# A change to a kernel

A Trainium2 kernel in Tile for eight cores. Each change is traced through the code before it is run; then its result is given, and at the end why.

## The inputs

From the reference program:

~~~python
kernel_name = 'mk_vit_tower_d1_tok_img768_r4_1944f4'
~~~

The reference program's inputs, by name, type and shape, before any split over the cores:

~~~text
x: bfloat16 [32, 3, 96, 96]
L0_tok_ln1_g: bfloat16 [768]
L0_tok_ln1_b: bfloat16 [768]
L0_tok_Wl: bfloat16 [768, 192]
L0_tok_bl: bfloat16 [192]
L0_tok_ln2_g: bfloat16 [192]
L0_tok_ln2_b: bfloat16 [192]
L0_attn_W_qkv: bfloat16 [192, 576]
L0_attn_b_qkv: bfloat16 [576]
L0_attn_W_out: bfloat16 [192, 192]
L0_attn_b_out: bfloat16 [192]
L0_ffn_w_router: bfloat16 [192, 8]
L0_ffn_wi: bfloat16 [8, 192, 768]
L0_ffn_wo: bfloat16 [8, 768, 192]
~~~

## The kernel

This version passes the check below.

~~~python
import ml_dtypes
import numpy as np
from concourse import mybir
from concourse.libnrt import PhysicalAddress, get_dma_mask_from_physical, logical_to_physical_core_id
BF = mybir.dt.bfloat16
F32 = mybir.dt.float32
ACT = mybir.ActivationFunctionType
ALU = mybir.AluOpType
AX = mybir.AxisListType
EPS = 1e-5
NEG = -30000.0
def input_shard_spec():
    return {"x": (("core_a", "core_b", "hbm"), None, None, None)}
class Consts:
    def __init__(self):
        self.cols, self.at, self.n = [], {}, 0
    def add(self, name, a):
        full = np.zeros((128, a.shape[1]), np.float32)
        full[: a.shape[0]] = a
        self.at[name] = (self.n, a.shape[0], a.shape[1])
        self.n += a.shape[1]
        self.cols.append(full)
    def array(self):
        return np.concatenate(self.cols, axis=1)
def make_consts():
    c = Consts()
    c.add("ident", np.eye(128))
    a = np.zeros((100, 36))
    pos = np.zeros((100, 72))
    for i in range(2):
        for q in range(36):
            a[64 * i + q, q + 1 :] = NEG
            pos[64 * i + q, 36 * i + q] = 1
    c.add("aneg", a)
    c.add("aneg3", np.concatenate([np.tile(a, (1, 3)), np.zeros((100, 20))], axis=1))
    c.add("pos", pos)
    sel = np.zeros((24, 8, 128))
    for g in range(8):
        for j in range(3):
            sel[3 * g + j, g, 36 * j : 36 * j + 36] = -1
    c.add("sel", sel.reshape(24, 1024))
    o = np.zeros((108, 2, 128))
    for p in range(108):
        j = p // 36
        for par in range(2):
            o[p, par, 48 * par + 16 * j : 48 * par + 16 * j + 16] = 1
    c.add("oblk", o.reshape(108, 256))
    c.add("tri", np.triu(np.ones((72, 72))))
    c.add("trs", np.triu(np.ones((72, 72)), 1))
    c.add("ones", np.ones((128, 96)))
    c.add("iota", np.tile(np.repeat(np.arange(1, 46), 8), (72, 1)))
    return c
def kernel(tc, ins, outs):
    nc = tc.nc
    out = outs[0]
    C = make_consts()
    cdram = nc.inline_tensor(C.array().astype(ml_dtypes.bfloat16), "cbf")
    km = np.zeros((128, 3), np.float32)
    for p in range(112):
        if p % 64 < 48:
            km[p, (p % 64) // 16] = 1
    fdram = nc.inline_tensor(np.concatenate([np.eye(128, dtype=np.float32), km], axis=1), "cf32")
    V, A, G, T, SP = nc.vector, nc.scalar, nc.gpsimd, nc.tensor, nc.sync
    with (
        tc.sbuf_pool(name="w", bufs=1) as wp,
        tc.psum_pool(name="ps", bufs=1) as pp,
    ):
        nbank = [0]
        def bank(i, shape, dt=F32):
            nbank[0] += 1
            return pp.tile(shape, dt, tag=f"b{i}", name=f"ps{nbank[0]}")
        def sb(shape, dt, name):
            return wp.tile(shape, dt, name=name)
        E = mybir.EngineType
        region = tc.manual_schedule(engines={E.PE, E.Activation, E.DVE, E.Pool})
        region.__enter__()
        xt = sb([112, 24, 96], BF, "xt")
        wg = sb([112, 8, 194], BF, "wg")
        fil = sb([128, 512], BF, "fil")
        selt = sb([16, 80], BF, "selt")
        V.memset(selt[:], 0.0)
        V.memset(fil[:].bitcast(F32), 0.0)
        V.memset(xt[32:64].bitcast(F32), 0.0)
        V.memset(wg[32:64].bitcast(F32), 0.0)
        def warm(b, n, cols=512):
            f = bank(b, [128, 512])
            for _ in range(n):
                T.matmul(f[:, 0:cols], fil[:, 0:128], fil[:, 0:cols], start=True, stop=True)
        x = ins["x"]
        Wl = ins["L0_tok_Wl"]
        wl = sb([48, 16, 192], BF, "wl")
        gb = sb([16, 2, 48], BF, "gb")
        wl_src = Wl[:, :].rearrange("(p k c) e -> c p k e", c=3, k=16)
        xv = x[:, :, :, :].rearrange("b c (hp p1) w -> c p1 b hp w", p1=16)
        def ldx(eng, c, b):
            eng.dma_start(out=xt[16 * c : 16 * c + 16, 6 * b : 6 * b + 6, :], in_=xv[c, :, b])
        def ldw(eng, c):
            eng.dma_start(out=wl[16 * c : 16 * c + 16], in_=wl_src[c])
        A.preload_act_table_set("natural_log_exp_and_others")
        G.dma_start(out=gb[:, 0], in_=ins["L0_tok_ln1_g"][:].rearrange("(p k) -> p k", p=16))
        G.affine_select(
            out=selt[:],
            in_=selt[:],
            compare_op=ALU.not_equal,
            fill=1.0,
            base=32,
            pattern=[[-1, 80]],
            channel_multiplier=1,
        )
        for c in range(3):
            ldw(SP, c)
        ldx(G, 0, 0)
        ldx(G, 1, 0)
        G.dma_start(out=gb[:, 1], in_=ins["L0_tok_ln1_b"][:].rearrange("(p k) -> p k", p=16))
        for c, b in ((2, 0), (2, 1), (0, 1), (2, 2), (0, 2), (0, 3), (2, 3)):
            ldx(SP, c, b)
        for c, b in ((1, 1), (1, 2), (1, 3)):
            ldx(G, c, b)
        bl = sb([1, 192], BF, "bl")
        g2 = sb([72, 192], BF, "g2")
        b2 = sb([72, 192], BF, "b2")
        G.dma_start(out=bl[:], in_=ins["L0_tok_bl"][:].rearrange("(o d) -> o d", o=1))
        cb = sb([128, C.n], BF, "cb")
        wr = sb([96, 2, 8], BF, "wr")
        cf = sb([128, 131], F32, "cf")
        wq = sb([97, 2, 576], BF, "wq")
        wo_ = sb([97, 2, 192], BF, "wout")
        SP.dma_start(out=wr[:], in_=ins["L0_ffn_w_router"][:, :].rearrange("(k p) c -> p k c", k=2))
        SP.dma_start(out=wo_[0:96], in_=ins["L0_attn_W_out"][:, :].rearrange("(k p) c -> p k c", k=2))
        SP.dma_start(out=cb[:], in_=cdram[:, :])
        SP.dma_start(out=wq[0:96], in_=ins["L0_attn_W_qkv"][:, :].rearrange("(k p) c -> p k c", k=2))
        SP.dma_start(out=cf[:], in_=fdram[:, :])
        G.dma_start(out=wo_[96:97, 1, :], in_=ins["L0_attn_b_out"][:].rearrange("(o d) -> o d", o=1))
        G.dma_start(out=g2[:], in_=ins["L0_tok_ln2_g"][:].partition_broadcast(72))
        G.dma_start(out=b2[:], in_=ins["L0_tok_ln2_b"][:].partition_broadcast(72))
        G.dma_start(out=wq[96:97, 1, :], in_=ins["L0_attn_b_qkv"][:].rearrange("(o d) -> o d", o=1))
        wi = sb([96, 8, 2, 768], BF, "wi")
        wo = sb([128, 8, 3, 2, 192], BF, "wo")
        for e in range(0, 8, 2):
            SP.dma_start(
                out=wi[:, e : e + 2].rearrange("p e k f -> p (e k) f"),
                in_=ins["L0_ffn_wi"][e : e + 2, :, :].rearrange("e (k p) f -> p (e k) f", k=2),
            )
        for e in range(0, 8, 2):
            SP.dma_start(
                out=wo[:, e : e + 2].rearrange("p e k s d -> p (e k) (s d)"),
                in_=ins["L0_ffn_wo"][e : e + 2, :, :].rearrange("e (k p s) d -> p (e k) (s d)", k=3, s=2),
            )
        def K(name):
            o, r, n = C.at[name]
            return cb[0:r, o : o + n]
        ident = K("ident")
        aneg, aneg3, pos = K("aneg"), K("aneg3"), K("pos")
        sel = K("sel").rearrange("p (g m) -> p g m", g=8)
        oblk = K("oblk").rearrange("p (a b) -> p a b", a=2)
        tri, trs = K("tri"), K("trs")
        o72 = K("ones")[0:72, 0:72]
        iota = K("iota").rearrange("p (c e) -> p c e", e=8)
        identf = cf[:, 0:128]
        kmask = cf[0:128, 128:131]
        eps = sb([128, 1], F32, "eps")
        V.memset(eps[:], EPS)
        on = sb([112, 96], BF, "on")
        V.memset(on[:], 1.0)
        V.memset(wg[0:48, :, 192:193], 1.0)
        V.memset(wg[64:112, :, 192:193], 1.0)
        xn = sb([72, 2, 224], BF, "xn")
        V.memset(xn[:, :, 192:224], 0.0)
        xnT = sb([97, 2, 144], BF, "xnT")
        aT = sb([97, 2, 144], BF, "aT")
        xz = sb([97, 2, 3, 4, 128], BF, "xz")
        vblk = [sb([108, 2, 2, 2, 128], BF, f"vblk{pr}") for pr in range(2)]
        kb = [sb([128, 4, 128], BF, f"kb{hh}") for hh in range(2)]
        wqk = sb([97, 2, 2, 2, 128], BF, "wqk")
        Gt = sb([72, 2, 8, 64], BF, "Gt")
        eo = sb([128, 4, 192], BF, "eo")
        ht = sb([128, 8, 6, 64], BF, "ht")
        every = sb([72, 7, 2, 192], BF, "every")
        def sm(name, shape, dt=F32):
            return wp.tile(shape, dt, name=name)
        def rstd_of(name, var_ap, shape):
            ln, r = sm(name + "l", shape), sm(name + "r", shape)
            A.activation(ln[:], var_ap, ACT.Ln, bias=eps[0:72])
            A.activation(r[:], ln[:], ACT.Exp, scale=-0.5)
            return r
        warm(7, 5)
        gp = bank(0, [48, 16])
        gq = bank(4, [48, 16])
        gbk = gb[:].rearrange("p g (k c) -> p g k c", c=3)
        def spread(dst, which):
            for c in range(3):
                T.matmul(dst[:], selt[:, 32 - 16 * c : 80 - 16 * c], gbk[:, which, :, c], start=(c == 0), stop=(c == 2))
        gs = sb([48, 16], F32, "gs")
        b1s = sb([48, 16], BF, "b1s")
        spread(gp, 0)
        V.tensor_copy(gs[:], gp[:])
        warm(7, 3)
        spread(gq, 1)
        A.copy(b1s[:], gq[:])
        for k in range(8):
            for s in range(2):
                o = wg[64 * s : 64 * s + 48, k, 0:192]
                i, g = wl[:, 8 * s + k], gs[:, 8 * s + k : 8 * s + k + 1]
                who = "VAVVAVVVAVVAVVAV"[2 * k + s]
                if who == "V":
                    V.tensor_scalar(o, i, g, None, ALU.mult)
                else:
                    A.activation(o, i, ACT.Copy, scale=g)
        Bp, cp_ = bank(1, [72, 192]), bank(3, [72, 192])
        for k in range(16):
            T.matmul(Bp[:], b1s[:, k : k + 1].to_broadcast([48, 72]), wl[:, k], start=(k == 0), stop=False)
        T.matmul(Bp[:], on[0:1, 0:72], bl[:], start=False, stop=True)
        for k in range(8):
            T.matmul(cp_[:], on[:, 0:72], wg[:, k, 0:192], start=(k == 0), stop=(k == 7))
        for hf in range(2):
            V.tensor_copy(xt[64:112, 12 * hf : 12 * hf + 12, 0:88], xt[0:48, 12 * hf : 12 * hf + 12, 8:96])
        xw = xt[:].rearrange("p r (w k) -> p (r w) k", k=16)
        y = [bank(i, [72, 193]) for i in (2, 6)]
        e2 = bank(0, [72, 2])
        Br, cs = sb([72, 192], F32, "Br"), sb([72, 192], F32, "cs")
        A.copy(Br[:], Bp[:])
        xsq, xs2 = [], []
        for t in range(2):
            xsq.append(sb([112, 72, 8], F32, f"xsq{t}"))
            xs2.append(sb([112, 72], BF, f"xs2{t}"))
            A.activation(xsq[t][:], xw[:, t::2, 0:8], ACT.Square)
            if t == 0:
                A.copy(cs[:], cp_[:])
        def y_of(t, ks):
            for k in ks:
                T.matmul(y[t][:], xw[:, t::2, k], wg[:, k, 0:193], start=(k == 0), stop=(k == 7))
        def e2_of(t):
            T.matmul(e2[:, t : t + 1], xs2[t][:], on[:, 0:1], start=True, stop=True)
        def red(t):
            with nc.allow_low_precision("partial sums of squares feed a bf16 matmul"):
                V.tensor_reduce(xs2[t][:], xsq[t][:], AX.X, ALU.add)
        def per_t(name, shape, dt=F32):
            return [sb(shape, dt, f"{name}{t}") for t in range(2)]
        nmu, msq, var = per_t("nmu", [72, 1]), per_t("msq", [72, 1]), per_t("var", [72, 1])
        z, yy, u, h, hc = (per_t(n, [72, 192]) for n in ("z", "yy", "u", "h", "hc"))
        lnt, r1, r2, r3w = per_t("lnt", [72, 3]), per_t("r1", [72, 1]), per_t("r2", [72, 1]), per_t("r3w", [72, 96])
        st2, st3 = per_t("st2", [72, 6]), per_t("st3", [72, 6])
        mv2, mv3 = per_t("mv2", [72, 2]), per_t("mv3", [72, 2])
        def mom(t):
            V.tensor_scalar(nmu[t][:], y[t][:, 192:193], -1.0 / 768, None, ALU.mult)
            V.scalar_tensor_tensor(msq[t][:], y[t][:, 192:193], -1.0 / 768, nmu[t][:], ALU.mult, ALU.mult)
        def var_of(t):
            V.scalar_tensor_tensor(var[t][:], e2[:, t : t + 1], 1.0 / 768, msq[t][:], ALU.mult, ALU.subtract)
            A.activation(lnt[t][:, 0:1], var[t][:], ACT.Ln, bias=eps[0:72])
            A.activation(r1[t][:], lnt[t][:, 0:1], ACT.Exp, scale=-0.5)
        def z_of(t):
            V.scalar_tensor_tensor(z[t][:], cs[:], nmu[t][:], y[t][:, 0:192], ALU.mult, ALU.add)
        def yy_of(t):
            V.scalar_tensor_tensor(yy[t][:], z[t][:], r1[t][:], Br[:], ALU.mult, ALU.add)
        def ln2(t):
            V.bn_stats(st2[t][:], yy[t][:])
            V.bn_aggr(mv2[t][:], st2[t][:])
            A.activation(lnt[t][:, 1:2], mv2[t][:, 1:2], ACT.Ln, bias=eps[0:72])
            A.activation(r2[t][:], lnt[t][:, 1:2], ACT.Exp, scale=-0.5)
        def u_of(t):
            V.scalar_tensor_tensor(u[t][:], yy[t][:], mv2[t][:, 0:1], g2[:], ALU.subtract, ALU.mult)
        def h_of(t):
            V.scalar_tensor_tensor(h[t][:], u[t][:], r2[t][:], b2[:], ALU.mult, ALU.add)
        def ln3(t):
            V.bn_stats(st3[t][:], h[t][:])
            V.bn_aggr(mv3[t][:], st3[t][:])
            A.activation(lnt[t][:, 2:3], mv3[t][:, 1:2], ACT.Ln, bias=eps[0:72])
            A.activation(r3w[t][:], lnt[t][:, 2:3].to_broadcast([72, 96]), ACT.Exp, scale=-0.5)
        def hc_of(t):
            V.tensor_scalar(hc[t][:], h[t][:], mv3[t][:, 0:1], None, ALU.subtract)
        y_of(0, range(8))
        red(0)
        mom(0)
        y_of(1, range(4))
        e2_of(0)
        y_of(1, range(4, 8))
        red(1)
        e2_of(1)
        var_of(0)
        z_of(0)
        mom(1)
        var_of(1)
        wrs = bank(5, [96, 8])
        for kc in range(2):
            T.matmul(wrs[:], on[0:96, :], wr[:, kc], start=(kc == 0), stop=(kc == 1))
        woT = bank(4, [96, 2, 2, 98], BF)
        for dh in range(2):
            for kc in range(2):
                r = 96 + kc
                T.transpose(woT[:, dh, kc, 0:r], wo_[0:r, kc, 96 * dh : 96 * dh + 96], ident[0:r, 0:r])
        warm(7, 9)
        wrc = sb([96, 2, 8], F32, "wrc")
        wrp = sb([96, 2, 2, 8], BF, "wrp")
        woTs = sb([96, 2, 2, 98], BF, "woTs")
        wrss = sb([96, 8], F32, "wrss")
        A.copy(wrss[:], wrs[:])
        A.copy(woTs[:, :, 0, 0:96], woT[:, :, 0, 0:96])
        A.copy(woTs[:, :, 1, 0:97], woT[:, :, 1, 0:97])
        G.memset(xnT[96:97, 1, :], 1.0)
        G.memset(aT[96:97, 1, :], 1.0)
        for hh in range(2):
            G.memset(kb[hh][:].bitcast(F32), 0.0)
        for pr in range(2):
            G.memset(vblk[pr][:].bitcast(F32), 0.0)
        G.memset(wqk[:].bitcast(F32), 0.0)
        for kc in range(2):
            r = 96 + kc
            for qk in range(2):
                src = wq[0:r, kc, 192 * qk : 192 * qk + 192].rearrange("p (h a c) -> p h a c", h=2, a=2)
                dst = wqk[0:r, kc, qk].rearrange("p h (a c) -> p h a c", a=2)[:, :, :, 0:48]
                if qk == 0:
                    G.tensor_scalar(dst, src, 0.25, None, ALU.mult)
                else:
                    G.tensor_copy(dst, src)
        G.tensor_scalar(wrss[:], wrss[:], 1.0 / 192, None, ALU.mult)
        G.tensor_tensor(
            out=wrc[:], in0=wr[:], in1=wrss[:].unsqueeze(1).to_broadcast([96, 2, 8]), op=ALU.subtract
        )
        G.tensor_copy(wrp[:, :, 0], wrc[:])
        G.tensor_tensor(out=wrp[:, :, 1], in0=wrc[:], in1=wrp[:, :, 0], op=ALU.subtract)
        G.memset(xz[:].bitcast(F32), 0.0)
        for j in range(3):
            G.memset(xz[96:97, 1, j, :, 36 * j : 36 * j + 36], 1.0)
        yy_of(0)
        z_of(1)
        ln2(0)
        yy_of(1)
        u_of(0)
        ln2(1)
        h_of(0)
        u_of(1)
        ln3(0)
        wrr = bank(5, [97, 2, 2, 8])
        for kc in range(2):
            r = 96 + kc
            for dh in range(2):
                T.matmul(
                    wrr[0:r, kc], woTs[:, dh, kc, 0:r], wrp[:, dh], start=(dh == 0), stop=(dh == 1)
                )
        wrf = sb([97, 2, 2, 8], F32, "wrf")
        wor = sb([97, 2, 2, 8], BF, "wor")
        S = [bank(1 + par, [100, 2, 2, 3, 36]) for par in range(2)]
        for par in range(2):
            T.matmul(
                S[par][:].rearrange("p h t j k -> p (h t j) k"),
                ident[0:100, 0:100],
                aneg.unsqueeze(1).to_broadcast([100, 12, 36]),
                start=True,
                stop=True,
            )
        htp = [bank((0, 4)[t], [96, 3, 72]) for t in range(2)]
        hT = per_t("hT", [96, 2, 72])
        def to_T(t):
            for kc in range(2):
                T.transpose(htp[t][:, kc], hc[t][:, 96 * kc : 96 * kc + 96], identf[0:72, 0:72])
        def to_xnT(t):
            T.matmul(htp[t][:, 2], r3w[t][:], identf[0:72, 0:72], start=True, stop=True)
            V.tensor_tensor(
                out=xnT[0:96, :, t::2],
                in0=hT[t][:],
                in1=htp[t][:, 2].unsqueeze(1).to_broadcast([96, 2, 72]),
                op=ALU.mult,
            )
        h_of(1)
        hc_of(0)
        to_T(0)
        A.copy(hT[0][:], htp[0][:, 0:2])
        ln3(1)
        to_xnT(0)
        hc_of(1)
        to_T(1)
        A.copy(hT[1][:], htp[1][:, 0:2])
        to_xnT(1)
        A.copy(wrf[0:96, 0], wrr[0:96, 0])
        A.copy(wrf[0:97, 1], wrr[0:97, 1])
        for j in range(3):
            G.tensor_copy(
                xz[0:96, :, j, :, 36 * j : 36 * j + 36],
                xnT[0:96].rearrange("p c (i q) -> p c i q", i=4),
            )
        for kc in range(2):
            r = 96 + kc
            G.tensor_tensor(out=wrf[0:r, kc, 0], in0=wrf[0:r, kc, 0], in1=wrf[0:r, kc, 1], op=ALU.add)
            G.tensor_copy(wor[0:r, kc, 0], wrf[0:r, kc, 0])
            G.tensor_tensor(out=wor[0:r, kc, 1], in0=wrf[0:r, kc, 0], in1=wor[0:r, kc, 0], op=ALU.subtract)
        qs = [sb([128, 144], BF, f"qs{hh}") for hh in range(2)]
        kp, qp = bank(7, [128, 2, 144]), bank(3, [128, 2, 144])
        for hh in range(2):
            for dst, qk in ((kp, 1), (qp, 0)):
                for kc in range(2):
                    r = 96 + kc
                    T.matmul(dst[:, hh], wqk[0:r, kc, qk, hh], xnT[0:r, kc], start=(kc == 0), stop=(kc == 1))
        V.tensor_tensor(
            out=kb[0][:, :, 0:108].rearrange("p i (j k) -> p i j k", j=3),
            in0=kp[:, 0].rearrange("p (i k) -> p i k", i=4).unsqueeze(2).to_broadcast([128, 4, 3, 36]),
            in1=kmask.unsqueeze(1).unsqueeze(3).to_broadcast([128, 4, 3, 36]),
            op=ALU.mult,
        )
        A.copy(qs[0][:], qp[:, 0])
        for j in range(3):
            A.activation(
                kb[1][:, :, 36 * j : 36 * j + 36],
                kp[:, 1].rearrange("p (i k) -> p i k", i=4),
                ACT.Copy,
                scale=kmask[:, j : j + 1],
            )
        V.tensor_copy(qs[1][:], qp[:, 1])
        opr = bank(5, [72, 400])
        op = opr[:, 0:384].rearrange("p (t d) -> p t d", t=2)
        raw = opr[:, 384:400].rearrange("p (t e) -> p t e", t=2)
        T.matmul(op[:, 0], identf[0:72, 0:72], h[0][:], start=True, stop=True)
        mx = sb([100, 2, 2, 2, 3], BF, "mx")
        def s_of(hh):
            for im in range(4):
                for par in range(2):
                    t, i, b = im // 2, im % 2, 64 * par
                    T.matmul(
                        S[par][64 * i : 64 * i + 36, hh, t],
                        qs[hh][b : b + 48, 36 * im : 36 * im + 36],
                        kb[hh][b : b + 48, im, 0:108],
                        start=False,
                        stop=True,
                        skip_group_check=True,
                    )
            for par in range(2):
                V.tensor_reduce(mx[:, par, :, hh], S[par][:, hh], AX.X, ALU.max)
        s_of(0)
        T.matmul(op[:, 1], identf[0:72, 0:72], h[1][:], start=False, stop=True, skip_group_check=True)
        s_of(1)
        st_ = [bank((3, 6)[par], [128, 2, 4, 36]) for par in range(2)]
        for par in range(2):
            T.matmul(
                st_[par][:].rearrange("p h (t i) q -> p (h t) (i q)", t=2),
                aneg3,
                pos.unsqueeze(1).to_broadcast([100, 4, 72]),
                start=True,
                stop=True,
            )
        for hh in range(2):
            for im in range(4):
                for par in range(2):
                    b = 64 * par
                    T.matmul(
                        st_[par][:, hh, im],
                        kb[hh][b : b + 48, im],
                        qs[hh][b : b + 48, 36 * im : 36 * im + 36],
                        start=False,
                        stop=True,
                        skip_group_check=True,
                    )
        vps = [bank((7, 0)[pr], [128, 2, 4, 3, 16]) for pr in range(2)]
        for im in range(4):
            for j in range(3):
                for kc in range(2):
                    r = 96 + kc
                    T.matmul(
                        vps[im // 2][:, im % 2, :, j],
                        xz[0:r, kc, j, im],
                        wq[0:r, kc, 384:576].rearrange("p (g j d) -> p g j d", g=4, j=3)[:, :, j],
                        start=(kc == 0),
                        stop=(kc == 1),
                    )
        for pr in range(2):
            for par in range(2):
                base = vblk[pr][:].rearrange("p i h a c -> p (i h) (a c)")
                A.copy(
                    base[:, :, 176 * par : 176 * par + 48],
                    vps[pr][0:108].rearrange("p i (h a) j d -> p (i h) a (j d)", h=2)[:, :, par],
                )
        mxT = sb([24, 100], BF, "mxT")
        tp = bank(1, [24, 100], BF)
        T.transpose(tp[:], mx[:].rearrange("p a t h j -> p (a t h j)"), ident[0:100, 0:100])
        V.tensor_copy(mxT[:], tp[:])
        for t in range(2):
            for kc in range(2):
                T.matmul(
                    raw[:, t], hT[t][:, kc], wrc[:, kc], start=False, stop=True, skip_group_check=True
                )
        pT = [sb([128, 2, 4, 36], BF, f"pT{par}") for par in range(2)]
        for par in range(2):
            for t in range(2):
                for hh in range(2):
                    for i in range(2):
                        T.matmul(
                            st_[par][:, hh, 2 * t + i],
                            sel[:, 4 * par + 2 * t + hh],
                            mxT[:, 64 * i : 64 * i + 36],
                            start=False,
                            stop=True,
                            skip_group_check=True,
                        )
            A.activation(pT[par][:], st_[par][:], ACT.Exp)
        dn, av = bank(2, [128, 2, 144]), bank(1, [128, 2, 144])
        ld, rd = per_t("ld", [96, 144]), per_t("rd", [96, 144])
        for hh in range(2):
            for par in range(2):
                T.matmul(
                    dn[:, hh],
                    oblk[:, par],
                    pT[par][0:108, hh].rearrange("p i q -> p (i q)"),
                    start=(par == 0),
                    stop=(par == 1),
                )
        V.reciprocal(rd[0][:], dn[0:96, 0])
        A.activation(ld[1][:], dn[0:96, 1], ACT.Ln)
        A.activation(rd[1][:], ld[1][:], ACT.Exp, scale=-1.0)
        for hh in range(2):
            for im in range(4):
                for par in range(2):
                    T.matmul(
                        av[:, hh, 36 * im : 36 * im + 36],
                        vblk[im // 2][:, im % 2, hh, par],
                        pT[par][0:108, hh, im],
                        start=(par == 0),
                        stop=(par == 1),
                    )
        for hh in range(2):
            V.tensor_tensor(out=aT[0:96, hh], in0=av[0:96, hh], in1=rd[hh][:], op=ALU.mult)
        for hh in range(2):
            r = 96 + hh
            for t in range(2):
                for pt in range(2):
                    T.matmul(
                        raw[:, t],
                        aT[0:r, hh, t::2],
                        wor[0:r, hh, pt],
                        start=False,
                        stop=True,
                        skip_group_check=True,
                    )
            for t in range(2):
                T.matmul(
                    op[:, t], aT[0:r, hh, t::2], wo_[0:r, hh], start=False, stop=True, skip_group_check=True
                )
        xn2 = per_t("xn2", [72, 192], BF)
        top = sb([72, 2, 8], F32, "top")
        M = sb([72, 2, 2, 8], BF, "M")
        st4, mv4 = sm("st4", [72, 2, 6]), sm("mv4", [72, 2, 2])
        for t in range(2):
            V.max(top[:, t], raw[:, t])
        V.tensor_tensor(
            out=M[:],
            in0=raw.unsqueeze(2).to_broadcast([72, 2, 2, 8]),
            in1=top[:, :, 0:2].unsqueeze(3).to_broadcast([72, 2, 2, 8]),
            op=ALU.is_equal,
        )
        for t in range(2):
            V.bn_stats(st4[:, t], op[:, t])
        for t in range(2):
            V.bn_aggr(mv4[:, t], st4[:, t])
        r4 = rstd_of("r4", mv4[:, :, 1], [72, 2])
        pb = bank(3, [72, 2, 2, 8])
        T.matmul(
            pb[:].rearrange("p t k e -> p t (k e)"),
            tri,
            M[:, 0].rearrange("p k e -> p (k e)").unsqueeze(1).to_broadcast([72, 2, 16]),
            start=True,
            stop=True,
        )
        T.matmul(pb[:, 0], trs, M[:, 1], start=False, stop=True, skip_group_check=True)
        T.matmul(pb[:, 1], tri, M[:, 1], start=False, stop=True, skip_group_check=True)
        for t in range(2):
            T.matmul(
                pb[:, :, 1],
                o72,
                M[:, t, 0].unsqueeze(1).to_broadcast([72, 2, 8]),
                start=False,
                stop=True,
                skip_group_check=True,
            )
        warm(7, 3)
        D = per_t("D", [72, 45, 8], BF)
        G.memset(Gt[:].bitcast(F32), 0.0)
        G.memset(ht[:].bitcast(F32), 0.0)
        G.memset(every[:].bitcast(F32), 0.0)
        pm = sb([72, 2, 2, 8], F32, "pm")
        pf = sb([72, 2, 8], BF, "pf")
        V.tensor_tensor(out=pm[:], in0=pb[:], in1=M[:], op=ALU.mult)
        V.tensor_tensor(out=pf[:], in0=pm[:, :, 0], in1=pm[:, :, 1], op=ALU.add)
        nb, nm = sm("nb", [72, 2]), sm("nm", [72, 2])
        for t in range(2):
            V.tensor_tensor(
                out=D[t][:],
                in0=iota,
                in1=pf[:, t].unsqueeze(1).to_broadcast([72, 45, 8]),
                op=ALU.is_equal,
            )
        V.scalar_tensor_tensor(nb[:], mv4[:, :, 0], -1.0, r4[:], ALU.mult, ALU.mult)
        A.activation(xn2[1][:], op[:, 1], ACT.Identity, bias=nb[:, 1:2], scale=r4[:, 1:2])
        V.tensor_scalar(xn2[0][:], op[:, 0], mv4[:, 0, 0:1], r4[:, 0:1], ALU.subtract, ALU.mult)
        V.scalar_tensor_tensor(nm[:], top[:, :, 0], -1.0, r4[:], ALU.mult, ALU.mult)
        ein = sb([96, 2, 8, 45], BF, "ein")
        eps_ = [bank((0, 6)[kc], [96, 45, 8]) for kc in range(2)]
        for t in range(2):
            for kc in range(2):
                T.matmul(
                    eps_[kc][:], xn2[t][:, 96 * kc : 96 * kc + 96], D[t][:], start=(t == 0), stop=(t == 1)
                )
        warm(7, 1)
        ex, den = sb([72, 2, 8], F32, "ex"), sm("den", [72, 2])
        for t in range(2):
            A.activation(
                ex[:, t],
                raw[:, t],
                ACT.Exp,
                bias=nm[:, t : t + 1],
                scale=r4[:, t : t + 1],
                accum_out=den[:, t : t + 1],
            )
        for eh in range(2):
            for kc in range(2):
                (V.tensor_copy if kc else A.copy)(
                    ein[:, kc, 4 * eh : 4 * eh + 4],
                    eps_[kc][:].rearrange("p c e -> p e c")[:, 4 * eh : 4 * eh + 4],
                )
        rden = sm("rden", [72, 2])
        V.reciprocal(rden[:], den[:])
        gate = sb([72, 2, 8], BF, "gate")
        V.tensor_tensor(out=gate[:], in0=ex[:], in1=rden[:].unsqueeze(2).to_broadcast([72, 2, 8]), op=ALU.mult)
        for t in range(2):
            G.tensor_tensor(
                out=Gt[:, t, :, 0:45],
                in0=D[t][:].rearrange("p c e -> p e c"),
                in1=gate[:, t].unsqueeze(2).to_broadcast([72, 8, 45]),
                op=ALU.mult,
            )
        cT = sb([128, 4, 2, 72], BF, "cT")
        for e in range(8):
            hp = bank((1, 2, 3, 7)[e % 4], [128, 6, 45])
            for f in range(6):
                kk, s = f // 2, f % 2
                for kc in range(2):
                    T.matmul(
                        hp[:, f],
                        wi[:, e, kc, 256 * kk + s : 256 * kk + 256 : 2],
                        ein[:, kc, e],
                        start=(kc == 0),
                        stop=(kc == 1),
                    )
            if e % 2:
                V.tensor_scalar(ht[:, e, :, 0:45], hp[:], 0.0, None, ALU.max)
            else:
                A.activation(ht[:, e, :, 0:45], hp[:], ACT.Relu)
        cp = bank(0, [128, 4, 2, 72], BF)
        for pr in range(4):
            for t in range(2):
                T.transpose(
                    cp[:, pr, t], Gt[:, t, 2 * pr : 2 * pr + 2].rearrange("p e s -> p (e s)"), ident[0:72, 0:72]
                )
        A.copy(cT[:], cp[:])
        zps = [bank((6, 4, 1, 2)[pr], [128, 192]) for pr in range(4)]
        for pr in range(4):
            for f in range(6):
                kk, s = f // 2, f % 2
                for j in range(2):
                    T.matmul(
                        zps[pr][64 * j : 64 * j + 64],
                        ht[:, 2 * pr + j, f],
                        wo[:, 2 * pr + j, kk, s],
                        start=(f == 0),
                        stop=(f == 5),
                        skip_group_check=True,
                    )
            (A.copy if pr % 2 else V.tensor_copy)(eo[:, pr], zps[pr][:])
        res = sb([72, 2, 192], BF, "res")
        for pr in range(4):
            for t in range(2):
                T.matmul(op[:, t], cT[:, pr, t], eo[:, pr], start=False, stop=True, skip_group_check=True)
        A.copy(res[:], op)
        region.__exit__(None, None, None)
        with tc.collective(replica_groups=[list(range(8))], shared_outs=[every[:]], sems=1) as cc:
            for arm in tc.SwitchCoreId([mybir.EngineType.Pool], n=128):
                rank = arm.logical % 8
                total = 0
                if rank == 0:
                    cc.wait_entry_barrier(synchronizes=[every[:]])
                    for r in range(1, 8):
                        src = logical_to_physical_core_id(arm.logical - rank + r)
                        total += bin(get_dma_mask_from_physical(src, arm.pa.phys)).count("1")
                    cc.wait_inc(cc.sems[0], total, acquire=[every[:]])
                else:
                    dst = PhysicalAddress.from_phys(logical_to_physical_core_id(arm.logical - rank))
                    cc.remote_dma(
                        every[:, rank - 1],
                        res[:],
                        remote_sem=cc.sems[0],
                        pid=dst.pnc,
                        routing_id=dst.rid,
                        dma_engine_mask=get_dma_mask_from_physical(arm.pa.phys, dst.phys),
                    )
        ov = out[:, :, :].rearrange("(r i) n d -> r (i n d)", r=8).rearrange("r (p f) -> p r f", p=72)
        SP.dma_start(out=ov[:, 0], in_=res[:].rearrange("p t d -> p (t d)"))
        SP.dma_start(out=ov[:, 1:8], in_=every[:].rearrange("p r t d -> p r (t d)"))
~~~

## The check

Each version is built for the chip and then run in the instruction-level simulator with its race detector on. The run must end, and the outputs must be finite and agree with the reference within bounds. A version can fail by a data race, a semaphore race, a deadlock, NaN or inf, wrong values, a read of memory that it has not written, or a refusal by the build. The simulator fills memory that was never written with NaN and refuses most reads of bytes that still belong to an earlier tile. Tile gives a tile its slot at its first write; tiles of one tag take their slots in the order in which the code first writes them, while other ready work may be reordered; a deadlock over slots is found when the kernel is built.

## Change 1, to the kernel above

~~~diff
--- before.py
+++ after.py
@@ -164,14 +164,13 @@
         V.memset(on[:], 1.0)
         V.memset(wg[0:48, :, 192:193], 1.0)
         V.memset(wg[64:112, :, 192:193], 1.0)
-        xn = sb([72, 2, 224], BF, "xn")
-        V.memset(xn[:, :, 192:224], 0.0)
         xnT = sb([97, 2, 144], BF, "xnT")
         aT = sb([97, 2, 144], BF, "aT")
         xz = sb([97, 2, 3, 4, 128], BF, "xz")
         vblk = [sb([108, 2, 2, 2, 128], BF, f"vblk{pr}") for pr in range(2)]
         kb = [sb([128, 4, 128], BF, f"kb{hh}") for hh in range(2)]
         wqk = sb([97, 2, 2, 2, 128], BF, "wqk")
+        wkm = sb([97, 2, 512], BF, "wkm")
         Gt = sb([72, 2, 8, 64], BF, "Gt")
         eo = sb([128, 4, 192], BF, "eo")
         ht = sb([128, 8, 6, 64], BF, "ht")
@@ -196,8 +195,9 @@
         V.tensor_copy(gs[:], gp[:])
         warm(7, 3)
         spread(gq, 1)
-        A.copy(b1s[:], gq[:])
         for k in range(8):
+            if k == 4:
+                V.tensor_copy(b1s[:], gq[:])
             for s in range(2):
                 o = wg[64 * s : 64 * s + 48, k, 0:192]
                 i, g = wl[:, 8 * s + k], gs[:, 8 * s + k : 8 * s + k + 1]
@@ -218,14 +218,13 @@
         y = [bank(i, [72, 193]) for i in (2, 6)]
         e2 = bank(0, [72, 2])
         Br, cs = sb([72, 192], F32, "Br"), sb([72, 192], F32, "cs")
-        A.copy(Br[:], Bp[:])
         xsq, xs2 = [], []
         for t in range(2):
             xsq.append(sb([112, 72, 8], F32, f"xsq{t}"))
             xs2.append(sb([112, 72], BF, f"xs2{t}"))
             A.activation(xsq[t][:], xw[:, t::2, 0:8], ACT.Square)
-            if t == 0:
-                A.copy(cs[:], cp_[:])
+        A.copy(cs[:], cp_[:])
+        A.copy(Br[:], Bp[:])
         def y_of(t, ks):
             for k in ks:
                 T.matmul(y[t][:], xw[:, t::2, k], wg[:, k, 0:193], start=(k == 0), stop=(k == 7))
@@ -241,9 +240,13 @@
         lnt, r1, r2, r3w = per_t("lnt", [72, 3]), per_t("r1", [72, 1]), per_t("r2", [72, 1]), per_t("r3w", [72, 96])
         st2, st3 = per_t("st2", [72, 6]), per_t("st3", [72, 6])
         mv2, mv3 = per_t("mv2", [72, 2]), per_t("mv3", [72, 2])
+        def nmu_of(t):
+            V.tensor_scalar(nmu[t][:], y[t][:, 192:193], -1.0 / 768, None, ALU.mult)
+        def msq_of(t):
+            V.scalar_tensor_tensor(msq[t][:], y[t][:, 192:193], -1.0 / 768, nmu[t][:], ALU.mult, ALU.mult)
         def mom(t):
-            V.tensor_scalar(nmu[t][:], y[t][:, 192:193], -1.0 / 768, None, ALU.mult)
-            V.scalar_tensor_tensor(msq[t][:], y[t][:, 192:193], -1.0 / 768, nmu[t][:], ALU.mult, ALU.mult)
+            nmu_of(t)
+            msq_of(t)
         def var_of(t):
             V.scalar_tensor_tensor(var[t][:], e2[:, t : t + 1], 1.0 / 768, msq[t][:], ALU.mult, ALU.subtract)
             A.activation(lnt[t][:, 0:1], var[t][:], ACT.Ln, bias=eps[0:72])
@@ -254,6 +257,7 @@
             V.scalar_tensor_tensor(yy[t][:], z[t][:], r1[t][:], Br[:], ALU.mult, ALU.add)
         def ln2(t):
             V.bn_stats(st2[t][:], yy[t][:])
+        def ln2b(t):
             V.bn_aggr(mv2[t][:], st2[t][:])
             A.activation(lnt[t][:, 1:2], mv2[t][:, 1:2], ACT.Ln, bias=eps[0:72])
             A.activation(r2[t][:], lnt[t][:, 1:2], ACT.Exp, scale=-0.5)
@@ -263,11 +267,12 @@
             V.scalar_tensor_tensor(h[t][:], u[t][:], r2[t][:], b2[:], ALU.mult, ALU.add)
         def ln3(t):
             V.bn_stats(st3[t][:], h[t][:])
+        def ln3b(t):
             V.bn_aggr(mv3[t][:], st3[t][:])
             A.activation(lnt[t][:, 2:3], mv3[t][:, 1:2], ACT.Ln, bias=eps[0:72])
             A.activation(r3w[t][:], lnt[t][:, 2:3].to_broadcast([72, 96]), ACT.Exp, scale=-0.5)
         def hc_of(t):
-            V.tensor_scalar(hc[t][:], h[t][:], mv3[t][:, 0:1], None, ALU.subtract)
+            (V if t else G).tensor_scalar(hc[t][:], h[t][:], mv3[t][:, 0:1], None, ALU.subtract)
         y_of(0, range(8))
         red(0)
         mom(0)
@@ -275,10 +280,13 @@
         e2_of(0)
         y_of(1, range(4, 8))
         red(1)
+        var_of(0)
         e2_of(1)
-        var_of(0)
         z_of(0)
-        mom(1)
+        nmu_of(1)
+        yy_of(0)
+        msq_of(1)
+        z_of(1)
         var_of(1)
         wrs = bank(5, [96, 8])
         for kc in range(2):
@@ -288,7 +296,7 @@
             for kc in range(2):
                 r = 96 + kc
                 T.transpose(woT[:, dh, kc, 0:r], wo_[0:r, kc, 96 * dh : 96 * dh + 96], ident[0:r, 0:r])
-        warm(7, 9)
+        warm(7, 11)
         wrc = sb([96, 2, 8], F32, "wrc")
         wrp = sb([96, 2, 2, 8], BF, "wrp")
         woTs = sb([96, 2, 2, 98], BF, "woTs")
@@ -302,9 +310,17 @@
             G.memset(kb[hh][:].bitcast(F32), 0.0)
         for pr in range(2):
             G.memset(vblk[pr][:].bitcast(F32), 0.0)
+        G.memset(xz[:].bitcast(F32), 0.0)
+        for j in range(3):
+            G.memset(xz[96:97, 1, j, :, 36 * j : 36 * j + 36], 1.0)
         G.memset(wqk[:].bitcast(F32), 0.0)
+        G.memset(wkm[:].bitcast(F32), 0.0)
         for kc in range(2):
             r = 96 + kc
+            src = wq[0:r, kc, 288:384].rearrange("p (a j c) -> p a j c", a=2, j=3)
+            for a in range(2):
+                dst = wkm[0:r, kc, 64 * a : 64 * a + 432].rearrange("p (j x) -> p j x", x=144)[:, :, 0:16]
+                G.tensor_copy(dst, src[:, a])
             for qk in range(2):
                 src = wq[0:r, kc, 192 * qk : 192 * qk + 192].rearrange("p (h a c) -> p h a c", h=2, a=2)
                 dst = wqk[0:r, kc, qk].rearrange("p h (a c) -> p h a c", a=2)[:, :, :, 0:48]
@@ -318,19 +334,16 @@
         )
         G.tensor_copy(wrp[:, :, 0], wrc[:])
         G.tensor_tensor(out=wrp[:, :, 1], in0=wrc[:], in1=wrp[:, :, 0], op=ALU.subtract)
-        G.memset(xz[:].bitcast(F32), 0.0)
-        for j in range(3):
-            G.memset(xz[96:97, 1, j, :, 36 * j : 36 * j + 36], 1.0)
-        yy_of(0)
-        z_of(1)
         ln2(0)
+        ln2b(0)
         yy_of(1)
         u_of(0)
         ln2(1)
         h_of(0)
+        ln2b(1)
         u_of(1)
         ln3(0)
-        wrr = bank(5, [97, 2, 2, 8])
+        wrr = bank(3, [97, 2, 2, 8])
         for kc in range(2):
             r = 96 + kc
             for dh in range(2):
@@ -355,22 +368,31 @@
                 T.transpose(htp[t][:, kc], hc[t][:, 96 * kc : 96 * kc + 96], identf[0:72, 0:72])
         def to_xnT(t):
             T.matmul(htp[t][:, 2], r3w[t][:], identf[0:72, 0:72], start=True, stop=True)
+            A.copy(r3b[t][:], htp[t][:, 2])
             V.tensor_tensor(
                 out=xnT[0:96, :, t::2],
-                in0=hT[t][:],
-                in1=htp[t][:, 2].unsqueeze(1).to_broadcast([96, 2, 72]),
+                in0=htp[t][:, 0:2],
+                in1=r3b[t][:].unsqueeze(1).to_broadcast([96, 2, 72]),
                 op=ALU.mult,
             )
+        r3b = per_t("r3b", [96, 72])
+        warm(7, 4)
         h_of(1)
+        ln3b(0)
         hc_of(0)
+        ln3(1)
+        ln3b(1)
+        hc_of(1)
+        opr = bank(5, [72, 384])
+        op = opr[:].rearrange("p (t d) -> p t d", t=2)
+        T.matmul(op[:, 0], identf[0:72, 0:72], h[0][:], start=True, stop=True)
         to_T(0)
+        to_T(1)
+        to_xnT(0)
         A.copy(hT[0][:], htp[0][:, 0:2])
-        ln3(1)
-        to_xnT(0)
-        hc_of(1)
-        to_T(1)
+        to_xnT(1)
         A.copy(hT[1][:], htp[1][:, 0:2])
-        to_xnT(1)
+        warm(7, 1)
         A.copy(wrf[0:96, 0], wrr[0:96, 0])
         A.copy(wrf[0:97, 1], wrr[0:97, 1])
         for j in range(3):
@@ -384,31 +406,32 @@
             G.tensor_copy(wor[0:r, kc, 0], wrf[0:r, kc, 0])
             G.tensor_tensor(out=wor[0:r, kc, 1], in0=wrf[0:r, kc, 0], in1=wor[0:r, kc, 0], op=ALU.subtract)
         qs = [sb([128, 144], BF, f"qs{hh}") for hh in range(2)]
-        kp, qp = bank(7, [128, 2, 144]), bank(3, [128, 2, 144])
-        for hh in range(2):
-            for dst, qk in ((kp, 1), (qp, 0)):
-                for kc in range(2):
-                    r = 96 + kc
-                    T.matmul(dst[:, hh], wqk[0:r, kc, qk, hh], xnT[0:r, kc], start=(kc == 0), stop=(kc == 1))
+        kp, kq = bank(7, [128, 144]), bank(6, [128, 3, 144])
+        qp = bank(3, [128, 2, 144])
+        xnr = [xnT[0 : 96 + kc, kc] for kc in range(2)]
+        def proj(dst, w):
+            for kc in range(2):
+                T.matmul(dst, w(kc, 96 + kc), xnr[kc], start=(kc == 0), stop=(kc == 1))
+        proj(kp[:], lambda kc, r: wqk[0:r, kc, 1, 0])
         V.tensor_tensor(
             out=kb[0][:, :, 0:108].rearrange("p i (j k) -> p i j k", j=3),
-            in0=kp[:, 0].rearrange("p (i k) -> p i k", i=4).unsqueeze(2).to_broadcast([128, 4, 3, 36]),
+            in0=kp[:].rearrange("p (i k) -> p i k", i=4).unsqueeze(2).to_broadcast([128, 4, 3, 36]),
             in1=kmask.unsqueeze(1).unsqueeze(3).to_broadcast([128, 4, 3, 36]),
             op=ALU.mult,
         )
+        proj(qp[:, 0], lambda kc, r: wqk[0:r, kc, 0, 0])
         A.copy(qs[0][:], qp[:, 0])
         for j in range(3):
-            A.activation(
-                kb[1][:, :, 36 * j : 36 * j + 36],
-                kp[:, 1].rearrange("p (i k) -> p i k", i=4),
-                ACT.Copy,
-                scale=kmask[:, j : j + 1],
-            )
+            proj(kq[:, j], lambda kc, r: wkm[0:r, kc, 128 * j : 128 * j + 128])
+        A.copy(
+            kb[1][:, :, 0:108].rearrange("p i (j k) -> p i j k", j=3),
+            kq[:].rearrange("p j (i k) -> p i j k", i=4),
+        )
+        proj(qp[:, 1], lambda kc, r: wqk[0:r, kc, 0, 1])
         V.tensor_copy(qs[1][:], qp[:, 1])
-        opr = bank(5, [72, 400])
-        op = opr[:, 0:384].rearrange("p (t d) -> p t d", t=2)
-        raw = opr[:, 384:400].rearrange("p (t e) -> p t e", t=2)
-        T.matmul(op[:, 0], identf[0:72, 0:72], h[0][:], start=True, stop=True)
+        T.matmul(op[:, 1], identf[0:72, 0:72], h[1][:], start=False, stop=True, skip_group_check=True)
+        raw = bank(4, [72, 2, 8])
+        T.matmul(raw[:], fil[0:72, 0:72], fil[0:72, 0:16], start=True, stop=True)
         mx = sb([100, 2, 2, 2, 3], BF, "mx")
         def s_of(hh):
             for im in range(4):
@@ -425,7 +448,6 @@
             for par in range(2):
                 V.tensor_reduce(mx[:, par, :, hh], S[par][:, hh], AX.X, ALU.max)
         s_of(0)
-        T.matmul(op[:, 1], identf[0:72, 0:72], h[1][:], start=False, stop=True, skip_group_check=True)
         s_of(1)
         st_ = [bank((3, 6)[par], [128, 2, 4, 36]) for par in range(2)]
         for par in range(2):
@@ -449,7 +471,7 @@
                         skip_group_check=True,
                     )
         vps = [bank((7, 0)[pr], [128, 2, 4, 3, 16]) for pr in range(2)]
-        for im in range(4):
+        def v_of(im):
             for j in range(3):
                 for kc in range(2):
                     r = 96 + kc
@@ -460,26 +482,25 @@
                         start=(kc == 0),
                         stop=(kc == 1),
                     )
-        for pr in range(2):
+        def v_out(pr, eng):
             for par in range(2):
                 base = vblk[pr][:].rearrange("p i h a c -> p (i h) (a c)")
-                A.copy(
+                eng(
                     base[:, :, 176 * par : 176 * par + 48],
                     vps[pr][0:108].rearrange("p i (h a) j d -> p (i h) a (j d)", h=2)[:, :, par],
                 )
+        v_of(0)
+        v_of(1)
+        v_out(0, A.copy)
         mxT = sb([24, 100], BF, "mxT")
         tp = bank(1, [24, 100], BF)
         T.transpose(tp[:], mx[:].rearrange("p a t h j -> p (a t h j)"), ident[0:100, 0:100])
         V.tensor_copy(mxT[:], tp[:])
-        for t in range(2):
-            for kc in range(2):
-                T.matmul(
-                    raw[:, t], hT[t][:, kc], wrc[:, kc], start=False, stop=True, skip_group_check=True
-                )
+        v_of(2)
         pT = [sb([128, 2, 4, 36], BF, f"pT{par}") for par in range(2)]
-        for par in range(2):
-            for t in range(2):
-                for hh in range(2):
+        for hh in range(2):
+            for par in range(2):
+                for t in range(2):
                     for i in range(2):
                         T.matmul(
                             st_[par][:, hh, 2 * t + i],
@@ -489,7 +510,9 @@
                             stop=True,
                             skip_group_check=True,
                         )
-            A.activation(pT[par][:], st_[par][:], ACT.Exp)
+                A.activation(pT[par][:, hh], st_[par][:, hh], ACT.Exp)
+        v_of(3)
+        v_out(1, V.tensor_copy)
         dn, av = bank(2, [128, 2, 144]), bank(1, [128, 2, 144])
         ld, rd = per_t("ld", [96, 144]), per_t("rd", [96, 144])
         for hh in range(2):
@@ -501,9 +524,9 @@
                     start=(par == 0),
                     stop=(par == 1),
                 )
-        V.reciprocal(rd[0][:], dn[0:96, 0])
-        A.activation(ld[1][:], dn[0:96, 1], ACT.Ln)
-        A.activation(rd[1][:], ld[1][:], ACT.Exp, scale=-1.0)
+            A.activation(ld[hh][:], dn[0:96, hh], ACT.Ln)
+        for hh in range(2):
+            A.activation(rd[hh][:], ld[hh][:], ACT.Exp, scale=-1.0)
         for hh in range(2):
             for im in range(4):
                 for par in range(2):
@@ -514,9 +537,14 @@
                         start=(par == 0),
                         stop=(par == 1),
                     )
-        for hh in range(2):
             V.tensor_tensor(out=aT[0:96, hh], in0=av[0:96, hh], in1=rd[hh][:], op=ALU.mult)
-        for hh in range(2):
+        for t in range(2):
+            for kc in range(2):
+                T.matmul(
+                    raw[:, t], hT[t][:, kc], wrc[:, kc], start=False, stop=True, skip_group_check=True
+                )
+        warm(7, 2)
+        def logit(hh):
             r = 96 + hh
             for t in range(2):
                 for pt in range(2):
@@ -528,10 +556,17 @@
                         stop=True,
                         skip_group_check=True,
                     )
+        def oproj(hh):
+            r = 96 + hh
             for t in range(2):
                 T.matmul(
                     op[:, t], aT[0:r, hh, t::2], wo_[0:r, hh], start=False, stop=True, skip_group_check=True
                 )
+        logit(0)
+        oproj(0)
+        logit(1)
+        oproj(1)
+        warm(7, 1)
         xn2 = per_t("xn2", [72, 192], BF)
         top = sb([72, 2, 8], F32, "top")
         M = sb([72, 2, 2, 8], BF, "M")
@@ -540,7 +575,7 @@
             V.max(top[:, t], raw[:, t])
         V.tensor_tensor(
             out=M[:],
-            in0=raw.unsqueeze(2).to_broadcast([72, 2, 2, 8]),
+            in0=raw[:].unsqueeze(2).to_broadcast([72, 2, 2, 8]),
             in1=top[:, :, 0:2].unsqueeze(3).to_broadcast([72, 2, 2, 8]),
             op=ALU.is_equal,
         )
@@ -568,7 +603,7 @@
                 stop=True,
                 skip_group_check=True,
             )
-        warm(7, 3)
+        warm(7, 5)
         D = per_t("D", [72, 45, 8], BF)
         G.memset(Gt[:].bitcast(F32), 0.0)
         G.memset(ht[:].bitcast(F32), 0.0)
~~~

### Trace

1. Hunks in order.
 (a) Tile `xn` and its memset go; SBUF tile `wkm` [97,2,512] BF comes.
 (b) `b1s` is copied from `gq` (bank 4) on Vector at k == 4, not on Scalar.
 (c) `Br` and `cs` copies come after both Squares.
 (d) `mom`, `ln2`, `ln3` are split; `hc_of(0)` goes to Pool.
 (e) `var_of(0)` precedes `e2_of(1)`; `yy_of(0)`, `z_of(1)` come earlier.
 (f) warm counts change (bank 7).
 (g) `xz` memsets move up; `wkm` is filled on Pool.
 (h) `wrr` goes from bank 5 to 3.
 (i) `to_xnT` uses new `r3b` [96,72] and reads `htp` directly.
 (j) `opr` (bank 5) shrinks to 384 columns and is written earlier.
 (k) K projection for hh=1 goes through `kq` (bank 6) and `wkm`; `proj` replaces the loop.
 (l) `raw` gets bank 4 and a zero matmul.
 (m) `v_of`/`v_out` are split; `pT` exps go per hh.
 (n) `rd[0]` becomes Exp(-Ln).
 (o) `aT`, the hT·wrc matmuls, `logit` and `oproj` are reordered.

2. Is `xn` still used? Later code names `xnT`, `xn2`, `xnr`; none is `xn[`. The removal leaves no reader.

3. `b1s`: its readers are the `Bp` matmuls after the k loop, so `V.tensor_copy(b1s[:], gq[:])` at k=4 precedes them. `gq` has no other reader, so bank 4 passes to `woT`. Vector reading PSUM and writing bf16 to SBUF is legal.

4. Split statistics. The V order is `bn_stats(0)`, `bn_aggr(0)`, `yy(1)`, `u(0)`, `bn_stats(1)`, `h(0)`, `bn_aggr(1)`, `u(1)`, `bn_stats(h0)`, `h(1)`, then `ln3b(0)`. `u_of(0)` needs `mv2[0]`, written; `u_of(1)` needs `mv2[1]`, written by `ln2b(1)` just before. `yy_of(1)` needs `z[1]` and `r1[1]`, from `z_of(1)` and `var_of(1)`, both earlier. `yy_of(0)` needs `r1[0]` and `Br`; Scalar runs Square 0, Square 1, `cs`, `Br`, then Ln/Exp, so no cycle arises. `z_of(1)` reads `y[1]` before anything else takes bank 6.

5. `e2` in bank 0: `e2_of(1)` has start=True while `e2[:,0]` holds a result. Does it lose column 0? The Trainium skill's PSUM page says that flag clears bits over the bank and not data, and column 0 is complete. V's read and PE's write touch one bank; Tile orders two engines on one bank within a tile, and V's read waits for nothing later on PE.

6. `hc_of(0)` on Pool: inputs `h[0]`, `mv3[0][:,0:1]` and output `hc[0]` are SBUF fp32, so the Pool ban on PSUM is respected. The Pool operations in front need `wq`, `wrss` (Scalar, from `wrs`) and `wr`; none waits on PE's `to_T`. Pool therefore reaches it, and `to_T(0)` follows.

7. `wkm` indices. Source `wq[...,288:384]` is K (192..383), half hh=1, as a=2, j=3, c=16: 96 columns. For a=0 the destination is 0:432, runs at 0, 144, 288. For a=1 it is 64:496 within 512, runs at 64, 208, 352. Block j takes 128j..128j+127: j=0 holds rows 0 and 64; j=1 holds 144-128=16 and 208-128=80; j=2 holds 32 and 96. That is exactly where `kmask` is 1 (p%64//16 == j); other columns are zero by the memset. Row 96 of kc=1 copies the K bias. The result equals the old masked `kb[1]`.

8. `kq` [128,3,144] is 432 fp32 = 1728 bytes, one bank. Each j runs kc=0 start, kc=1 accumulate; j=1's start clears bits of the finished j=0 only. `A.copy` maps "p j (i k) -> p i j k" to [128,4,3,36], as the output. Columns 108:128 of `kb[1]` keep the memset zeros.

9. Bank 3 order up to `pb`: `cp_`, `wrr`, `qp`, `st_[0]`, `pb`. `wrr`'s first write needs `cs` copied, which is long before. `qp`'s first write needs both `wrf` copies; these sit on Scalar behind `hT[1]`, whose inputs precede `qp` on PE. `st_[0]` needs `qs[1]`, issued earlier on V. No slot cycle. Bank 6 up to `eps_[1]`: `y[1]`, `kq`, `st_[1]`, `eps_[1]`: `kq`'s only reader precedes `s_of`. Bank 7: `kp` is read by V, then `vps[0]` by `v_out(0)`, and then warms, which have no readers. Bank 0: `htp[0]` has its readers before `v_of(2)`.

10. `to_xnT`: V takes `htp[t][:,0:2]` from PSUM and `r3b[t]` from SBUF, one PSUM tensor input, which the skill requires. Without the copy, both would be PSUM. `r3b` is defined before the first call and written by `A.copy` before V reads. Can Scalar's `hT[0]` copy collide with V's read of bank 0? Both access the same tile, so Tile's bank tracking orders them.

11. `op`: `op[:,0]` start=True clears bank 5; `op[:,1]` with start=False finds clear bits and overwrites. No later start touches bank 5 before the `oproj` and final matmuls, so these accumulate. Bank 5's previous tile `wrs` was read by `wrss`.

12. `raw` [72,2,8] in bank 4: could it accumulate on stale data? `T.matmul(raw[:], fil[0:72, 0:72], fil[0:72, 0:16], start=True, ...)` writes 16 zero columns (fil memset to 0) and sets their bits. The output has free shape (2,8) against 16 in rhs; counts agree, and `S[par][..., hh, t]` (3,36) against 108 shows the builder takes such a pair. The slot needs `htp[1]` released: `r3b[1]`, V multiply and `hT[1]` are all earlier in their queues. Next user `zps[1]` follows `ex`, raw's last reader.

13. `pT` per hh: indentation puts the exp inside `for par`, after its four sel matmuls. The index 4·par+2t+hh matches mx row 12par+6t+3hh+j. hh=1 matmuls add to other columns of the same bank, ordered by Tile. `dn` reads hh halves already written.

14. `v_of(3)` and `v_out(1)` on V come before `av` im=2,3 reads `vblk[1]`; V has one PSUM input. V's `mxT` copy precedes, so PE's sel matmuls are not blocked by `v_out(1)`.

15. `dn[0:96]`: `oblk` covers rows 0..95, so Ln gets positive sums for hh=0 as for hh=1. Exp(-Ln) errs by many fp32 ULP, far under the bf16 rounding of `aT`. `dn[:,1]`'s start spares the data of column block 0.

16. `aT[:,hh]` sits inside the hh loop after its eight matmuls, with `rd[hh]` written before. `logit` needs `wor` (Pool, no PE dependence beyond `wrr`) and `oproj` needs `aT`. The logit terms are the same set, so only fp32 addition order shifts; a routing tie could move in principle.

17. Weighing: no unordered access, slot cycle, unwritten read or index error was met. The riskiest new access is the accumulation in `raw` on bank 4, closed by the zero matmul with start=True. The residual risk is the Pool pointer-scalar form and near-tie routing. The forecast is that the version passes.

Verdict before the run: it passes the check (chance of passing: 88 in 100).

### Result

The version passed the check.

## Why change 1 passed

A near version deadlocked:

~~~text
concourse.bass_interp.DeadlockException: Deadlock detected!
Tile ps19_421 (needed by I-422, InstMatmult from kernel.py::388) is waiting for a slot of tag 'b5' of pool 'ps' (bufs=1); all of that tag's slots are held by ps13_389.
If the tiles on a line above must be live at the same time, raise bufs= for their tag or give some of them another tag.
Core 0, ins I-423, InstMatmult from kernel.py::368 deadlocked waiting for instruction I-422, InstMatmult from kernel.py::388 to start in instruction I-423
Core 0, ins I-424, InstMatmult from kernel.py::368 deadlocked waiting for instruction I-423, InstMatmult from kernel.py::368 to start in instruction I-424
[cut]
~~~

From that version to this one:

~~~diff
--- before.py
+++ after.py
@@ -344,5 +344,5 @@
         u_of(1)
         ln3(0)
-        wrr = bank(5, [97, 2, 2, 8])
+        wrr = bank(3, [97, 2, 2, 8])
         for kc in range(2):
             r = 96 + kc
~~~

The easiest place to break was the early write of `opr`. The change moves `T.matmul(op[:, 0], identf[0:72, 0:72], h[0][:], start=True, stop=True)` ahead of `to_T(0)`, and `opr = bank(5, [72, 384])` has one slot. `wrr = bank(3, [97, 2, 2, 8])` keeps it right: bank 5's previous tile is then `wrs`, released by `A.copy(wrss[:], wrs[:])` much earlier.

In the near version `wrr` held 'b5'. Counting `bank` calls, `ps13` is `wrr` and `ps19` is `opr`, the two tiles that the message names. The `opr` matmul (I-422) waited for the two `wrf` copies. These stand on Scalar behind `A.copy(r3b[0]...)`, which needs PE work queued behind I-422; I-423 and I-424 fit the `to_T` transposes. The message prints the slot wait and the PE queue; the Scalar leg is not in the printed part and is read from the code.

In bank 3 the next tile, `qp`, is first written after `kp`'s projection, which needs `xnT`, so everything the `wrf` copies wait for precedes it on PE. The kernel before the change also had `wrr` in bank 5, but there the `opr` matmul stood after the projections. The message shows the deciding fact: the only slot of 'b5' was still held by `ps13` when `opr` needed it.

The trace in hindsight. The forecast was right. Steps 9 and 11 decided it: step 9 follows `wrr` from `cs` to `qp` in bank 3, and step 11 finds `wrs` as bank 5's previous tile. Step 17 ranks `raw` as the riskiest access, while the near version broke at `opr`.

Step 16 is false: "`wor` (Pool, no PE dependence beyond `wrr`)". The `wor` operations follow the `xz` copies on Pool, which read `xnT`, and that needs the PE results in `htp`; the `wrf` copies also stand behind the `hT` copies. The order still holds, because that PE work precedes `logit`. The same step is also wrong that "only fp32 addition order shifts": each column of `raw` adds its terms in the same order as before, now onto a zero, and what can shift is `aT[0:96, 0]`, because `rd[0]` is now Exp(-Ln) instead of a reciprocal.

The run settles, for the check's inputs, the doubts about Pool's pointer scalar in `hc_of(0)` and near-tie routing. Behaviour on a chip: not run.

To carry over. When a matmul into a single-slot PSUM tag is moved earlier, find the tag's previous tile and check that its last readers do not queue behind work that needs PE instructions issued after that matmul.
